# A change to a kernel

A Trainium2 kernel in raw Bass for eight cores. Each change is traced through the code before it is run; then its result is given, and at the end why.

## The inputs

From the reference program:

~~~python
kernel_name = 'mk_xattn_seq_d2_seqx_r8_94ce6d'
~~~

The reference program's inputs, by name, type and shape, before any split over the cores:

~~~text
x: float32 [4, 256, 256]
ctx_2048: float32 [4, 256, 256]
mask_BxS2_bf1: bool [4, 256]
L0_xattn_Wq: float32 [256, 256]
L0_xattn_Wk: float32 [256, 256]
L0_xattn_Wv: float32 [256, 256]
L0_xattn_Wo: float32 [256, 256]
L0_xattn_ln_gamma: float32 [256]
L0_xattn_ln_beta: float32 [256]
L0_xattn_gate: float32 [1]
L1_xattn_ln1_scale: float32 [256]
L1_xattn_ln1_offset: float32 [256]
L1_xattn_wq1: float32 [256, 2048]
L1_xattn_bq1: float32 [2048]
L1_xattn_wk1: float32 [256, 2048]
L1_xattn_bk1: float32 [2048]
L1_xattn_wv1: float32 [256, 2048]
L1_xattn_bv1: float32 [2048]
L1_xattn_wo1: float32 [2048, 256]
L1_xattn_bo1: float32 [256]
L1_xattn_bias_k1: float32 [1, 1, 16, 128]
L1_xattn_bias_v1: float32 [1, 1, 16, 128]
L1_xattn_ln2_scale: float32 [256]
L1_xattn_ln2_offset: float32 [256]
L1_xattn_wq2: float32 [256, 2048]
L1_xattn_bq2: float32 [2048]
L1_xattn_wk2: float32 [256, 2048]
L1_xattn_bk2: float32 [2048]
L1_xattn_wv2: float32 [256, 2048]
L1_xattn_bv2: float32 [2048]
L1_xattn_wo2: float32 [2048, 256]
L1_xattn_bo2: float32 [256]
L1_xattn_bias_k2: float32 [1, 1, 16, 128]
L1_xattn_bias_v2: float32 [1, 1, 16, 128]
L1_xattn_ln_mlp_scale: float32 [256]
L1_xattn_ln_mlp_offset: float32 [256]
L1_xattn_w_fc1: float32 [256, 1024]
L1_xattn_b_fc1: float32 [1024]
L1_xattn_w_fc2: float32 [1024, 256]
L1_xattn_b_fc2: float32 [256]
~~~

## The kernel

This version passes the check below. Parts that the changes do not touch are left out, as marked.

~~~python
from contextlib import ExitStack
import numpy as np
import concourse.bass as bass
from concourse import mybir
from concourse.alu_op_type import AluOpType as ALU
ACT = mybir.ActivationFunctionType
F32 = mybir.dt.float32
F32R = mybir.dt.float32r
U8 = mybir.dt.uint8
AX_X = mybir.AxisListType.X
P = 128
CORES = 8
BATCH, SEQ, HID = 4, 256, 256
QH = BATCH * SEQ // CORES // P
assert QH == 1
KT = HID // P
TT = SEQ // P
HEADS = 16
EPS = 1e-5
HD0 = HID // HEADS
SLOT0 = 32
HT0 = P // HD0
G0_PAIR = SLOT0 // HD0
# ... lines 24 to 26 left out
LAYERS = 2
HD = 128
SCALE = float(HD) ** -0.5
QUAD = 4
QW = QUAD * HD
QUADS = LAYERS * HEADS // QUAD
LQ = HEADS // QUAD
PAIRS = LAYERS * HEADS // 2
LP = HEADS // 2
TOK = SEQ + 1
KW = SEQ + 2
FF = 1024
FT = FF // P
WARM_UP = 10
VSLOTS = 4
PT_SLOTS = 4
WSLOTS = 2
W2_AT, W2_PARTS = 10, 4
C_LN = 0
NORMS = 4
C_GATE = C_LN + NORMS * 2 * KT
C_B1 = C_GATE + 1
C_OWN = C_B1 + FT
C_BQ = C_OWN + G0_PAIR
C_BK = C_BQ + LAYERS * HEADS
C_BIASK = C_BK + LAYERS * HEADS
C_BIASV = C_BIASK + LAYERS * HEADS
C_END = C_BIASV + LAYERS * HEADS
G0 = HEADS // 2
V, K, Q, A = "V", "K", "Q", "A"
GATED_FILL = {1: [(V, 0, 0)], 2: [(V, 0, 1)], 3: [(K, 0)], 4: [(K, 1)], 5: [(V, 1, 0)], 6: [(V, 1, 1)], 7: [(K, 2)],
              8: [(K, 3)], 9: [(V, 2, 0)]}
END_FILL = [
# ... lines 60 to 63 left out
STEP_FILL = {
# ... lines 65 to 67 left out
BETA_AT = {2: -8, 3: -5, 4: 0, 5: 1, 6: 7, 7: 9}
GATED_AT = -(G0 + 3)
ACT_HI = {-12: [(V, 0, 0), (V, 0, 1)], -10: [(K, 0, 0), (K, 0, 1)], -9: [(V, 1, 0)], -8: [(V, 1, 1)],
# ... lines 71 to 75 left out
POOL_LO = {-12: [(V, 0, 1)], -10: [(K, 0, 0), (K, 0, 1)], -9: [(V, 1, 0)],
# ... lines 77 to 95 left out
RING = projection_order()
RING_AT = {item: i for i, item in enumerate(RING)}
RING_BANKS = 3
def build_program(nc, x_rows, x_t, ctx_rows, ctx_t, mask_rows, cols, ident_in, w0q, w0k, w0v, w0o,
                  wv, wk, wq, wo, bv_rows, out_rows, w1, w2, out):
    with ExitStack() as ctx:
        def sb(name, shape, dt=F32, on=ctx):
            return on.enter_context(nc.sbuf_tensor(name, shape, dt))
        def sem(name):
            return ctx.enter_context(nc.semaphore(name))
        sc = ctx.enter_context(nc.psum_tensor("sc", [P, 2, 512], F32))
        pt_ps = ctx.enter_context(nc.psum_tensor("pt_ps", [P, 512], F32))
        a_ps = ctx.enter_context(nc.psum_tensor("a_ps", [P, 512], F32))
        o_ps = ctx.enter_context(nc.psum_tensor("o_ps", [P, 512], F32))
        ring = [ctx.enter_context(nc.psum_tensor(f"ring{i}", [P, 512], F32)) for i in range(RING_BANKS)]
        def ring_bank(item):
            return ring[RING_AT[item] % RING_BANKS]
        prm = sb("prm", [P, C_END])
        ident = sb("ident", [P, P])
        x = sb("x", [P, HID])
        xb = sb("xb", [P, HID])
        xn = sb("xn", [P, HID])
        zero, eps = sb("zero", [P, P]), sb("eps", [P, 1])
        hT = sb("hT", [P, KT, P])
        rows_b = sb("rows_b", [P, LAYERS + 1, HID])
        ln_st, ln_mv = sb("ln_st", [P, TT, 6]), sb("ln_mv", [P, TT, 2])
        ln_sd, ln_rstd = sb("ln_sd", [P, TT]), sb("ln_rstd", [P, TT])
        ct_raw = sb("ct_raw", [P, KT, SEQ])
        ctxH, ctxL = sb("ctxH", [P, KT, SEQ], F32R), sb("ctxL", [P, KT, SEQ], F32R)
        unread = sb("unread", [P, 2 * NORMS])
        told = sb("told", [P, 2])
        nb, sm, rs = sb("nb", [P, 2, 2]), sb("sm", [P, 2, 2]), sb("rs", [P, 2, 2])
        pr = sb("pr", [P, 2, 2, KW])
        pt = sb("pt", [P, PT_SLOTS, 512])
        wv_raw, wk_raw, wq_raw = [sb(n, [P, 2, KT * QW]) for n in ("wv_raw", "wk_raw", "wq_raw")]
        wo_raw = sb("wo_raw", [P, QUAD * HID])
        wvH, wvL = sb("wvH", [P, WSLOTS, KT, QW], F32R), sb("wvL", [P, WSLOTS, KT, QW], F32R)
# ... lines 133 to 136 left out
        beta_rows = nc.dram_tensor("beta_rows", (QUADS, QW), F32).ap()
# ... lines 138 to 141 left out
        kH, kL = sb("kH", [P, VSLOTS, QUAD, KW], F32R), sb("kL", [P, VSLOTS, QUAD, KW], F32R)
        v = sb("v", [P, VSLOTS, TT, QW])
        a_last = sb("a_last", [P, 2, P])
        aH, aL = sb("aH", [P, 2, 2, P], F32R), sb("aL", [P, 2, 2, P], F32R)
        gated = ctx.enter_context(ExitStack())
        rows_in = gated.enter_context(ExitStack())
        c_rows, c_n = sb("c_rows", [P, TT, HID], F32, rows_in), sb("c_n", [P, TT, HID], F32, rows_in)
        rows_in.close()
        s0 = sb("s0", [P, 2, 2, SEQ], F32, gated)
        xt_raw = sb("xt_raw", [P, KT, P], F32, gated)
        anT = sb("anT", [P, KT, SEQ], F32, gated)
        w0q_s, w0k_s, w0v_s = [sb(n, [P, KT, HID], F32, gated) for n in ("w0q_s", "w0k_s", "w0v_s")]
        w0o_s = sb("w0o_s", [P, NG0, HID], F32, gated)
        q0mH, q0mL = [sb(n, [P, G0_PAIR, KT * P], F32R, gated) for n in ("q0mH", "q0mL")]
        k0H, k0L = [sb(n, [P, KT, SEQ], F32R, gated) for n in ("k0H", "k0L")]
        v0p = sb("v0p", [P, TT, HEADS, SLOT0], F32, gated)
        mask8, maskb = sb("mask8", [P, SEQ], U8, gated), sb("maskb", [P, SEQ], F32, gated)
        a0 = sb("a0", [P, NG0, P], F32, gated)
        gated.close()
        w1_s = sb("w1_s", [P, KT, FF])
        w2_s, w2H, w2L = sb("w2_s", [P, FT, HID]), sb("w2H", [P, FT, HID], F32R), sb("w2L", [P, FT, HID], F32R)
        gel = wq_raw[:, 0].rearrange("p (f q) -> p f q", q=P)
        gelH, gelL = [t[:, 0].rearrange("p k (f q) -> p (k f) q", q=P) for t in (wvH, wvL)]
        res = sb("res", [P, HID])
        d_crows = sem("d_crows")
        d_xt, d_w0q, d_prm, d_ident, d_w0k, d_w0v, d_w0o = [
            sem("d_" + n) for n in ("xt", "w0q", "prm", "ident", "w0k", "w0v", "w0o")]
        d_ct, d_mask, d_x, d_rows, d_w1, d_w2, d_out = [
            sem("d_" + n) for n in ("ct", "mask", "x", "rows", "w1", "w2", "out")]
        d_wv, d_wk, d_wq, d_beta = [[sem(f"d_{n}{i}") for i in range(2)] for n in ("wv", "wk", "wq", "beta")]
        d_bv, d_rows_out = sem("d_bv"), sem("d_rows_out")
        d_wo = [sem(f"d_wo{h}") for h in range(2)]
        c_hi, c_lo = sem("c_hi"), sem("c_lo")
        wv_hi, wv_lo, wk_hi, wk_lo = [
            [sem(f"{n}{i}") for i in range(WSLOTS)] for n in ("wv_hi", "wv_lo", "wk_hi", "wk_lo")]
        wo_hi, wo_lo = sem("wo_hi"), sem("wo_lo")
        beta_done, kb_diff, kb_scaled, kb_hi, kb_lo, kb_in = [
            sem(n) for n in ("beta_done", "kb_diff", "kb_scaled", "kb_hi", "kb_lo", "kb_in")]
        ln_stat, ln_agg, ln_dev, ln_rs, ln_xn, ln_tr, ln_aff = [
            sem(n) for n in ("ln_stat", "ln_agg", "ln_dev", "ln_rs", "ln_xn", "ln_tr", "ln_aff")]
        consts = sem("consts")
        q0_mm, q0m_hi, q0m_lo, k0_mm, k0_hi, k0_lo, v0_mm, v0_zero, v0_cp = [
            sem(n) for n in ("q0_mm", "q0m_hi", "q0m_lo", "k0_mm", "k0_hi", "k0_lo",
                             "v0_mm", "v0_zero", "v0_cp")]
        mask_s, mask_ready, gate_t, a0_cp, o0_mm = [
            sem(n) for n in ("mask_s", "mask_ready", "gate_t", "a0_cp", "o0_mm")]
# ... lines 188 to 194 left out
        as_f32 = lambda ap: ap.bitcast(F32)
        def w2_part(tile, i):
            f = FT // W2_PARTS
            return tile[:, i * f:(i + 1) * f, :]
        def context_bank(kt):
            return (ring_bank("LN0"), pt_ps)[kt]
        def gated_head(k, h):
            return k // 2 * HG0 + k % 2 + 2 * h
        def three_passes(pe, dst, lhs, rhs, first, last):
            pe.matmul(dst, lhs[0], rhs[0], start=first, stop=False)
            pe.matmul(dst, lhs[0], rhs[1], start=False, stop=False)
            return pe.matmul(dst, lhs[1], rhs[0], start=False, stop=last)
# ... lines 207 to 220 left out
        def split_count(n, halves):
            return n // WSLOTS * 2 + halves
        def heads_bank(p, h):
            hh = h if p == PAIRS - 1 else p % 2 * 2 + h
            return (ring_bank((A, p)) if p == PAIRS - 1 else a_ps)[:, hh * P:(hh + 1) * P]
        def half(ap, h):
            return ap[:, h * 512:(h + 1) * 512]
        def flat(ap):
            return ap.rearrange("p a b -> p (a b)")
        block = ctx.enter_context(nc.Block())
        @block.sync
        def _(sp):
            def load_wv(n):
                if n >= 2:
                    sp.wait_ge(wv_hi[(n - 2) % WSLOTS], split_count(n - 2, 2))
                    sp.wait_ge(wv_lo[(n - 2) % WSLOTS], split_count(n - 2, 2))
                sp.dma_start(wv_raw[:, n % 2, :], wv[n]).then_inc(d_wv[n % 2], 16)
            def load_wk(n):
                if n >= 2:
                    sp.wait_ge(wk_hi[(n - 2) % WSLOTS], split_count(n - 2, 2))
                    sp.wait_ge(wk_lo[(n - 2) % WSLOTS], split_count(n - 2, 2))
                sp.dma_start(wk_raw[:, n % 2, :], wk[n]).then_inc(d_wk[n % 2], 16)
            def load_beta(n):
                if n >= 2:
                    sp.wait_ge(v_add, TT * (n - 2) + TT)
                if n == 0:
                    sp.wait_ge(d_rows_out, 16)
                src = beta_rows[n]
                sp.dma_start(beta[:, n % 2, :], bass.AP(tensor=src.tensor, offset=src.offset,
                                                        ap=[[0, P], [1, QW]])).then_inc(d_beta[n % 2], 16)
            def load_wq(n):
                if n >= 2:
                    sp.wait_ge(q_mm, 2 * (n - 2) + 2)
                sp.dma_start(wq_raw[:, n % 2, :], wq[n]).then_inc(d_wq[n % 2], 16)
            def load_wo(n, h):
                if n >= 1:
                    sp.wait_ge(wo_hi, 2 * n + h - 1)
                    sp.wait_ge(wo_lo, 2 * n + h - 1)
                sp.dma_start(half(wo_raw, h), half(wo[n], h)).then_inc(d_wo[h], 16)
            def load_x():
                sp.dma_start(x[:, :], x_rows).then_inc(d_x, 16)
            def load_rows():
                sp.dma_start(flat(rows_b[:, :, :]), bass.AP(tensor=out_rows.tensor, offset=out_rows.offset,
                                                            ap=[[0, P], [1, (LAYERS + 1) * HID]])).then_inc(d_rows, 16)
            def load_w1():
                sp.wait_ge(x_add, 1)
                sp.dma_start(flat(w1_s[:, :, :]), w1).then_inc(d_w1, 16)
            def load_w2():
                sp.wait_ge(x_add, 1)
                sp.dma_start(flat(w2_s[:, :, :]), w2).then_inc(d_w2, 16)
            sp.dma_start(flat(c_rows[:, :, :]), ctx_rows).then_inc(d_crows, 16)
            sp.dma_start(ident[:, :], ident_in).then_inc(d_ident, 16)
            sp.dma_start(flat(bv_s[:, :, :]), bv_rows).then_inc(d_bv, 16)
            sp.dma_start(prm[:, :], cols).then_inc(d_prm, 16)
            sp.dma_start(mask8[:, :], mask_rows).then_inc(d_mask, 16)
            sp.dma_start(flat(xt_raw[:, :, :]), x_t).then_inc(d_xt, 16)
            sp.dma_start(flat(w0q_s[:, :, :]), w0q).then_inc(d_w0q, 16)
            sp.dma_start(flat(w0k_s[:, :, :]), w0k).then_inc(d_w0k, 16)
            sp.dma_start(flat(w0v_s[:, :, :]), w0v).then_inc(d_w0v, 16)
            sp.dma_start(flat(ct_raw[:, :, :]), ctx_t).then_inc(d_ct, 16)
            sp.wait_ge(beta_done, 1)
            sp.dma_start(beta_rows, beta_s[:, :]).then_inc(d_rows_out, 16)
            load_wv(0)
            load_wk(0)
            load_wv(1)
            load_beta(0)
            load_wk(1)
            load_beta(1)
            sp.dma_start(flat(w0o_s[:, :, :]), w0o).then_inc(d_w0o, 16)
            done_at = {item[:2]: step for step in sorted(POOL_LO) for item in POOL_LO[step]}
            later = [(2 * (n - 1) + h, load_wo, n, h) for n in range(1, QUADS) for h in range(2)]
            for n in range(2, QUADS):
                later += [(done_at[V, n - 2], load_wv, n), (BETA_AT[n], load_beta, n),
                          (done_at[K, n - 2], load_wk, n), (2 * (n - 2) - 1, load_wq, n)]
            later += [(-8, load_wq, 0), (-6, load_wq, 1), (-5, load_wo, 0, 0), (-5, load_wo, 0, 1)]
            later += [(7.5, load_w2), (9, load_w1), (-7.5, load_x), (-4.5, load_rows)]
            for step, load, *quad in sorted(later, key=lambda entry: entry[0]):
                load(*quad)
            sp.wait_ge(f2_add, 1)
            sp.dma_start(out, res[:, :]).then_inc(d_out, 16)
            sp.wait_ge(d_out, 16)
        @block.tensor
        def _(pe):
            def take_bank(item):
                i = RING_AT[item]
                if i >= RING_BANKS:
                    pe.wait_ge(*released(RING[i - RING_BANKS]))
                return ring_bank(item)
            def norm_transposes(i):
                pe.wait_ge(ln_xn, TT + i)
                for kt in range(KT):
                    mm = pe.transpose(pt_ps[:, kt * P:(kt + 1) * P], xn[:, kt * P:(kt + 1) * P], ident[:, :])
                mm.then_inc(ln_tr, 1)
            def project_v(n, tt):
                dst = take_bank((V, n, tt))
                pe.wait_ge(wv_lo[n % WSLOTS], split_count(n, 2))
                for kt in range(KT):
                    t = slice(tt * P, (tt + 1) * P)
                    w = n % WSLOTS
                    mm = three_passes(pe, dst[:, :], (ctxH[:, kt, t], ctxL[:, kt, t]),
                                      (wvH[:, w, kt, :], wvL[:, w, kt, :]), kt == 0, kt == KT - 1)
                mm.then_inc(v_mm, 1)
            def project_k(p):
                dst = take_bank((K, p))
                n = p // 2
                pe.wait_ge(wk_lo[n % WSLOTS], split_count(n, 2))
                for h in range(2):
                    for kt in range(KT):
                        c = (p % 2 * 2 + h) * HD
                        mm = three_passes(pe, dst[:, h * SEQ:(h + 1) * SEQ],
                                          (wkH[:, n % WSLOTS, kt, c:c + HD], wkL[:, n % WSLOTS, kt, c:c + HD]),
                                          (ctxH[:, kt, :], ctxL[:, kt, :]), kt == 0, kt == KT - 1)
                mm.then_inc(k_mm, 1)
            def project_q(p):
                dst = take_bank((Q, p))
                n = p // 2
                pe.wait_ge(d_wq[n % 2], 16 * (n // 2 + 1))
                pe.wait_ge(ln_aff, KT * (p // LP + 2))
                for h in range(2):
                    for kt in range(KT):
                        c = kt * QW + (p % 2 * 2 + h) * HD
                        mm = pe.matmul(dst[:, h * P:(h + 1) * P], wq_raw[:, n % 2, c:c + HD], hT[:, kt, :],
                                       start=kt == 0, stop=kt == KT - 1)
                mm.then_inc(q_mm, 1)
            def fill(items):
                for item in items:
                    if item[0] == V:
                        project_v(*item[1:])
                    else:
                        project_k(*item[1:])
            def keep_warm(products):
                for _ in range(products):
                    pe.matmul(sc[:, 0, 0:P], zero[:, :], zero[:, :], start=True, stop=True)
            pe.wait_ge(consts, 1)
            keep_warm(WARM_UP)
            pe.wait_ge(d_ident, 16)
            for tt in range(TT):
                pe.wait_ge(ln_xn, tt + 1)
                for kt in range(KT):
                    mm = pe.transpose(context_bank(kt)[:, tt * P:(tt + 1) * P], c_n[:, tt, kt * P:(kt + 1) * P],
                                      ident[:, :])
            mm.then_inc(ln_tr, 1)
            pe.wait_ge(d_xt, 16)
            pe.wait_ge(d_w0q, 16)
            for t in range(KT):
                for kt in range(KT):
                    mm = pe.matmul(ring_bank("Q0")[:, t * P:(t + 1) * P], w0q_s[:, kt, t * P:(t + 1) * P],
                                   xt_raw[:, kt, :], start=kt == 0, stop=kt == KT - 1)
            mm.then_inc(q0_mm, 1)
            def gated_keys(t):
                if t == 0:
                    pe.wait_ge(d_w0k, 16)
                    pe.wait_ge(ln_aff, KT)
                else:
                    pe.wait_ge(k0_lo, t)
                for kt in range(KT):
                    mm = pe.matmul(ring_bank("K0")[:, t * SEQ:(t + 1) * SEQ], w0k_s[:, kt, t * P:(t + 1) * P],
                                   anT[:, kt, :], start=kt == 0, stop=kt == KT - 1)
                mm.then_inc(k0_mm, 1)
            def gated_rows():
                dst = a_ps
                pe.wait_ge(d_w0v, 16)
                for tt in range(TT):
                    for kt in range(KT):
                        mm = pe.matmul(dst[:, tt * HID:(tt + 1) * HID], anT[:, kt, tt * P:(tt + 1) * P],
                                       w0v_s[:, kt, :], start=kt == 0, stop=kt == KT - 1)
                mm.then_inc(v0_mm, 1)
            def transposes(s):
                pe.wait_ge(s_norm, s + 1)
                if s >= 1:
                    pe.wait_ge(pt_cp, s)
                for h in range(2):
                    for tt in range(TT):
                        c = (h * TT + tt) * P
                        mm = pe.transpose(pt_ps[:, c:c + P], pr[:, s % 2, h, tt * P:(tt + 1) * P], ident[:, :])
                mm.then_inc(t_mm, 1)
            def gated_scores(k):
                if k == 0:
                    pe.wait_ge(q0m_lo, G0_PAIR)
                else:
                    pe.wait_ge(s_max, k)
# ... lines 402 to 424 left out
            def gated_output(g):
                if g == 0:
                    pe.wait_ge(d_w0o, 16)
                pe.wait_ge(a0_cp, g + 1)
                mm = pe.matmul(o_ps[:, 0:HID], a0[:, g, :], w0o_s[:, g, :], start=g == 0, stop=g == NG0 - 1)
                if g == NG0 - 1:
                    mm.then_inc(o0_mm, 1)
            gated_keys(0)
            gated_rows()
            for k in range(G0 + 2):
                if k >= 2:
                    transposes(k - 2)
                if k == 1:
                    gated_keys(1)
                    gated_scores(k)
                    pe.wait_ge(c_lo, 1)
                fill(GATED_FILL.get(k, []))
                if k < G0 and k != 1:
# ... lines 443 to 463 left out
            def values(p):
                n = p // 2
                pe.wait_ge(pt_cp, G0 + p + 1)
                pe.wait_ge(v_add, TT * n + TT)
                if p == 0:
                    pe.wait_ge(a0_cp, NG0)
# ... lines 470 to 544 left out
            keep_warm(4)
            pe.wait_ge(d_w1, 16)
            for i in range(FT // 2):
                dst = take_bank(("F", i))
# ... lines 549 to 564 left out
        def _(act):
            def norm_affine(i, kt, dst, src):
                act.wait_ge(ln_tr, i + 1)
                c = C_LN + i * 2 * KT + kt
                act.activation(dst, src, ACT.Identity, bias=prm[:, c + KT:c + KT + 1],
                               scale=prm[:, c:c + 1]).then_inc(ln_aff, 1)
            def gated_keys_hi(t):
                act.wait_ge(k0_mm, t + 1)
                act.activation(k0H[:, t, :], ring_bank("K0")[:, t * SEQ:(t + 1) * SEQ], ACT.Copy).then_inc(k0_hi, 1)
            def load_table(func, i):
                act.activation(unread[:, i:i + 1], eps[:, :], func)
            def norm_deviation(i):
                tiles = TT if i == 0 else 1
                act.wait_ge(ln_agg, TT + i)
                act.activation(ln_sd[:, 0:tiles], ln_mv[:, 0:tiles, 1], ACT.Sqrt,
                               bias=eps[:, :]).then_inc(ln_dev, 1)
            def splits_hi(step):
                for kind, n, h in ACT_HI.get(step, []):
                    raw, hi, loaded, done, used = {
                        V: (wv_raw, wvH, d_wv, wv_hi, v_mm), K: (wk_raw, wkH, d_wk, wk_hi, k_mm)}[kind]
                    act.wait_ge(loaded[n % 2], 16 * (n // 2 + 1))
                    if n >= WSLOTS:
                        act.wait_ge(used, 2 * (n - WSLOTS) + 2)
                    act.activation(half(flat(hi[:, n % WSLOTS]), h), half(raw[:, n % 2, :], h),
                                   ACT.Copy).then_inc(done[n % WSLOTS], 1)
            def exponentials(s, src, scale, width):
                act.wait_ge(s_max, s + 1)
                if s >= 2:
                    act.wait_ge(t_mm, s - 1)
                    act.wait_ge(s_rs, s - 1)
                for h in range(2):
                    e = act.activation(pr[:, s % 2, h, 0:width], src[:, h, 0:width], ACT.Exp,
                                       bias=nb[:, s % 2, h:h + 1], scale=scale, accum_out=sm[:, s % 2, h:h + 1])
                e.then_inc(s_exp, 1)
            def copy_transposed(s):
                act.wait_ge(t_mm, s + 1)
                if s >= PT_SLOTS:
                    act.wait_ge(pv_mm, s - PT_SLOTS + 1)
                act.activation(pt[:, s % PT_SLOTS, :], pt_ps[:, :], ACT.Copy).then_inc(pt_cp, 1)
            def key_hi(p):
                act.wait_ge(k_mm, p + 1)
                n = p // 2
                if n >= VSLOTS:
                    act.wait_ge(s_mm, G0 + 2 * (n - VSLOTS) + 2)
                act.activation(kH[:, n % VSLOTS, p % 2 * 2:p % 2 * 2 + 2, 0:SEQ],
                               ring_bank((K, p))[:, :].rearrange("p (h t) -> p h t", h=2),
                               ACT.Copy, scale=SCALE).then_inc(k_hi, 1)
            def query_hi(p):
                act.wait_ge(q_mm, p + 1)
                if p >= 2:
                    act.wait_ge(s_mm, G0 + p - 1)
                for h in range(2):
                    c = C_BQ + 2 * p + h
                    act.activation(qH[:, p % 2, h, :], ring_bank((Q, p))[:, h * P:(h + 1) * P], ACT.Identity,
                                   bias=prm[:, c:c + 1]).then_inc(q_hi, 1)
            def values_hi(p):
                act.wait_ge(pv_mm, G0 + p + 1)
                if p >= 2:
                    act.wait_ge(o_mm, p - 1)
                for h in range(2):
                    c = C_BIASV + 2 * p + h
                    dst = aH[:, p % 2, h, :] if p < PAIRS - 1 else a_last[:, h, :]
                    act.activation(dst, heads_bank(p, h), ACT.Identity, bias=prm[:, c:c + 1]).then_inc(a_hi, 1)
            def fill_hi(items):
                for item in items:
                    if item[0] == K:
                        key_hi(item[1])
            act.wait_ge(consts, 2)
            load_table(ACT.Sqrt, 0)
            norm_deviation(0)
            load_table(ACT.Exp, 1)
            act.wait_ge(d_prm, 16)
            act.activation(prm[:, C_GATE:C_GATE + 1], prm[:, C_GATE:C_GATE + 1], ACT.Tanh).then_inc(gate_t, 1)
            act.wait_ge(kb_scaled, 1)
            act.activation(kbH[:, :], kb_s[:, :], ACT.Copy).then_inc(kb_hi, 1)
            norm_affine(0, 0, anT[:, 0, :], context_bank(0)[:, 0:SEQ])
            act.wait_ge(d_ct, 16)
            for kt in range(KT):
                act.activation(ctxH[:, kt, :], ct_raw[:, kt, :], ACT.Copy).then_inc(c_hi, 1)
            gated_keys_hi(0)
            splits_hi(GATED_AT - 1)
            for k in range(G0 + 3):
                if k >= 4 and k % 2 == 0:
                    g = (k - 4) // 2
                    act.wait_ge(pv_mm, k - 2)
                    act.activation(a0[:, g, :], a_ps[:, g * P:(g + 1) * P], ACT.Copy).then_inc(a0_cp, 1)
                if 2 <= k < G0 + 2:
                    copy_transposed(k - 2)
                if k == 1:
                    gated_keys_hi(1)
                fill_hi(GATED_FILL.get(k - 1, []))
                splits_hi(GATED_AT + k)
# ... lines 657 to 696 left out
            for f in range(FT):
                act.wait_ge(f1_mm, f // 2 + 1)
                act.activation(gel[:, f, :], ring_bank(("F", f // 2))[:, f % 2 * P:(f % 2 + 1) * P], ACT.Gelu,
                               bias=prm[:, C_B1 + f:C_B1 + f + 1]).then_inc(f1_gelu, 1)
        @block.vector
        def _(dve):
            def norm(i, srcs, dsts, done):
                for t, src in enumerate(srcs):
                    if i == 0:
                        dve.wait_ge(d_crows, 16)
                    dve.bn_stats(ln_st[:, t, :], src).then_inc(ln_stat, 1)
                dve.wait_ge(ln_stat, done + len(srcs))
                for t in range(len(srcs)):
                    dve.bn_aggr(ln_mv[:, t, :], ln_st[:, t, :]).then_inc(ln_agg, 1)
                t = len(srcs)
                dve.wait_ge(ln_dev, i + 1)
                dve.reciprocal(ln_rstd[:, 0:t], ln_sd[:, 0:t]).then_inc(ln_rs, 1)
                dve.wait_ge(ln_rs, i + 1)
                for t, (src, dst) in enumerate(zip(srcs, dsts)):
                    dve.tensor_scalar(dst, src, ln_mv[:, t, 0:1], ln_rstd[:, t:t + 1],
                                      ALU.subtract, ALU.mult).then_inc(ln_xn, 1)
            def maxima(p):
                s = G0 + p
                dve.wait_ge(s_mm, s + 1)
                dve.wait_ge(s_exp, s - 1)
                dve.tensor_reduce(nb[:, s % 2, :], sc[:, :, 0:TOK], AX_X, ALU.max, negate=True).then_inc(s_max, 1)
            def normalise(s):
                dve.wait_ge(s_exp, s + 1)
                dve.reciprocal(rs[:, s % 2, :], sm[:, s % 2, :]).then_inc(s_rs, 1)
                dve.wait_ge(s_rs, s + 1)
                for h in range(2):
                    t = dve.tensor_scalar(pr[:, s % 2, h, 0:SEQ], pr[:, s % 2, h, 0:SEQ],
                                          rs[:, s % 2, h:h + 1], None, ALU.mult, ALU.add, accum_out=told[:, h:h + 1])
                t.then_inc(s_norm, 1)
            def value_add(n, tt):
                dve.wait_ge(v_mm, TT * n + tt + 1)
                dve.wait_ge(d_beta[n % 2], 16 * (n // 2 + 1))
                if n >= VSLOTS:
                    dve.wait_ge(pv_mm, G0 + 2 * (n - VSLOTS) + 2)
                dve.tensor_tensor(v[:, n % VSLOTS, tt, :], ring_bank((V, n, tt))[:, :], beta[:, n % 2, :],
                                  ALU.add).then_inc(v_add, 1)
            def key_lo(p):
                n = p // 2
                dve.wait_ge(k_hi, p + 1)
                hh = p % 2 * 2
                dve.scalar_tensor_tensor(kL[:, n % VSLOTS, hh:hh + 2, 0:SEQ],
                                         ring_bank((K, p))[:, :].rearrange("p (h t) -> p h t", h=2), SCALE,
                                         as_f32(kH[:, n % VSLOTS, hh:hh + 2, 0:SEQ]),
                                         ALU.mult, ALU.subtract).then_inc(k_lo, 1)
            def query_lo(p):
                dve.wait_ge(q_hi, 2 * p + 2)
                for h in range(2):
                    c = C_BQ + 2 * p + h
                    dve.scalar_tensor_tensor(qL[:, p % 2, h, :], ring_bank((Q, p))[:, h * P:(h + 1) * P],
                                             prm[:, c:c + 1], as_f32(qH[:, p % 2, h, :]),
                                             ALU.add, ALU.subtract).then_inc(q_lo, 1)
            def values_lo(p):
                dve.wait_ge(a_hi, 2 * p + 2)
                for h in range(2):
                    c, hh = C_BIASV + 2 * p + h, p % 2 * 2 + h
                    dve.scalar_tensor_tensor(aL[:, p % 2, h, :], a_ps[:, hh * P:(hh + 1) * P], prm[:, c:c + 1],
                                             as_f32(aH[:, p % 2, h, :]), ALU.add, ALU.subtract).then_inc(a_lo, 1)
            def split_wo_hi(n, h):
                dve.wait_ge(d_wo[h], 16 * (n + 1))
                if n >= 2:
                    dve.wait_ge(o_mm, 2 * (n - 2) + 2)
                dve.tensor_copy(half(flat(woH[:, n % 2]), h), half(wo_raw[:, :], h)).then_inc(wo_hi, 1)
            def fill_lo(items):
                for item in items:
                    if item[0] == V:
                        value_add(*item[1:])
                    else:
                        key_lo(item[1])
            def mask_queries():
                src = ring_bank("Q0")[:, 0:KT * P]
                for i in range(G0_PAIR):
                    dve.tensor_scalar(q0mH[:, i, :], src, prm[:, C_OWN + i:C_OWN + i + 1], None,
                                      ALU.mult).then_inc(q0m_hi, 1)
                for i in range(G0_PAIR):
                    dve.wait_ge(q0m_hi, i + 1)
                    dve.scalar_tensor_tensor(q0mL[:, i, :], src, prm[:, C_OWN + i:C_OWN + i + 1],
                                             as_f32(q0mH[:, i, :]), ALU.mult, ALU.subtract).then_inc(q0m_lo, 1)
            def gated_keys_lo(t):
                dve.wait_ge(k0_hi, t + 1)
                dve.tensor_tensor(k0L[:, t, :], ring_bank("K0")[:, t * SEQ:(t + 1) * SEQ], as_f32(k0H[:, t, :]),
                                  ALU.subtract).then_inc(k0_lo, 1)
            def gated_values_copy():
                dve.wait_ge(v0_zero, 1)
                dve.wait_ge(v0_mm, 1)
                dve.tensor_copy(v0p[:, :, :, 0:HD0].rearrange("p t h d -> p (t h) d"),
                                a_ps[:, :].rearrange("p (n d) -> p n d", d=HD0)).then_inc(v0_cp, 1)
            def gated_maxima(k):
                dve.wait_ge(s_mm, k + 1)
                if k >= 2:
                    dve.wait_ge(s_exp, k - 1)
                for h in range(2):
                    t = dve.tensor_tensor_reduce(
                        out=s0[:, k % 2, h, :], in0=sc[:, h, 0:SEQ], in1=maskb[:, :],
                        scale=-1.0, scalar=3.0e38, op0=ALU.add, op1=ALU.min, accum_out=nb[:, k % 2, h:h + 1])
                t.then_inc(s_max, 1)
            dve.memset(zero[:, :], 0.0).then_inc(consts, 1)
            dve.memset(eps[:, :], EPS).then_inc(consts, 1)
            norm(0, [c_rows[:, t, :] for t in range(TT)], [c_n[:, t, :] for t in range(TT)], 0)
            dve.wait_ge(d_prm, 16)
            dve.wait_ge(ln_tr, 1)
            dve.tensor_scalar(anT[:, 1, :], context_bank(1)[:, 0:SEQ], prm[:, C_LN + 1:C_LN + 2],
                              prm[:, C_LN + KT + 1:C_LN + KT + 2], ALU.mult, ALU.add).then_inc(ln_aff, 1)
            dve.wait_ge(d_mask, 16)
            dve.tensor_copy(maskb[:, :], mask8[:, :]).then_inc(mask_s, 1)
            dve.wait_ge(mask_s, 1)
            dve.tensor_scalar(maskb[:, :], maskb[:, :], 1.0, 3.0e38, ALU.subtract, ALU.mult).then_inc(mask_s, 1)
            dve.wait_ge(mask_s, 2)
            dve.tensor_scalar(maskb[:, :], maskb[:, :], 10.0, None, ALU.mult).then_inc(mask_ready, 1)
            dve.wait_ge(mask_ready, 1)
            dve.wait_ge(q0_mm, 1)
            mask_queries()
            gated_keys_lo(0)
            gated_maxima(0)
            dve.wait_ge(wv_hi[0], 1)
            dve.tensor_tensor(half(flat(wvL[:, 0]), 0), half(wv_raw[:, 0, :], 0), as_f32(half(flat(wvH[:, 0]), 0)),
                              ALU.subtract).then_inc(wv_lo[0], 1)
            gated_values_copy()
            for k in range(G0):
                if k >= 1:
                    gated_maxima(k)
                fill_lo(GATED_FILL.get(k - 1, []))
                if k == 1:
                    gated_keys_lo(1)
                normalise(k)
            for k in range(G0 - 1, G0 + 2):
                fill_lo(GATED_FILL.get(k, []))
            fill_lo(END_FILL[0]["values"])
            dve.wait_ge(d_x, 16)
            dve.wait_ge(gate_t, 1)
            for l in range(LAYERS):
                first, last = l * LP, (l + 1) * LP - 1
                if l == 0:
                    dve.wait_ge(o0_mm, 1)
                    dve.scalar_tensor_tensor(x[:, :], o_ps[:, 0:HID], prm[:, C_GATE:C_GATE + 1], x[:, :],
                                             ALU.mult, ALU.add).then_inc(x_add, 1)
                else:
                    dve.wait_ge(o_mm, l * LP)
                    dve.wait_ge(xb_add, l)
                    dve.tensor_tensor(x[:, :], o_ps[:, 0:HID], xb[:, :], ALU.add).then_inc(x_add, 1)
                dve.wait_ge(x_add, l + 1)
                norm(l + 1, [x[:, :]], [xn[:, :]], TT + l)
# ... lines 843 to 845 left out
                for p in range(first, min(last + 2, PAIRS - 2)):
# ... lines 847 to 858 left out
                    if W2_AT <= p < W2_AT + W2_PARTS:
                        i = p - W2_AT
                        dve.wait_ge(d_w2, 16)
                        dve.tensor_copy(w2_part(w2H, i), w2_part(w2_s, i)).then_inc(w2_hi, 1)
                    if p == last + 1:
# ... lines 864 to 881 left out
            for kt in range(KT):
                dve.tensor_scalar(hT[:, kt, :], pt_ps[:, kt * P:(kt + 1) * P],
                                  prm[:, c + kt:c + kt + 1], prm[:, c + KT + kt:c + KT + kt + 1],
                                  ALU.mult, ALU.add).then_inc(ln_aff, 1)
            dve.wait_ge(d_rows, 16)
            dve.tensor_tensor(xb[:, :], o_ps[:, 0:HID], rows_b[:, LAYERS, :], ALU.add).then_inc(xb_add, 1)
            for i in range(FT // 2):
                f = slice(2 * i, 2 * i + 2)
                dve.wait_ge(f1_gelu, 2 * i + 2)
                dve.tensor_copy(gelH[:, f, :], gel[:, f, :]).then_inc(gel_hi, 1)
                dve.wait_ge(gel_hi, i + 1)
                dve.tensor_tensor(gelL[:, f, :], gel[:, f, :], as_f32(gelH[:, f, :]), ALU.subtract).then_inc(gel_lo, 1)
            dve.wait_ge(xb_add, LAYERS + 1)
            dve.wait_ge(f2_mm, 1)
            dve.tensor_tensor(res[:, :], o_ps[:, 0:HID], xb[:, :], ALU.add).then_inc(f2_add, 1)
        @block.gpsimd
        def _(pool):
            def key_bias(n):
                if n >= VSLOTS:
                    pool.wait_ge(s_mm, G0 + 2 * (n - VSLOTS) + 2)
                for dst, src in ((kH, kbH), (kL, kbL)):
                    t = pool.tensor_scalar(dst[:, n % VSLOTS, :, SEQ:KW],
                                           as_f32(src[:, n * QUAD:(n + 1) * QUAD]).unsqueeze(2).to_broadcast(
                                               [P, QUAD, KW - SEQ]), 1.0, 1.0, ALU.mult, ALU.mult)
                t.then_inc(kb_in, 1)
            def splits_lo(step):
                for kind, n, h in POOL_LO.get(step, []):
                    raw, hi, lo, ready, done = {
                        V: (wv_raw, wvH, wvL, wv_hi, wv_lo), K: (wk_raw, wkH, wkL, wk_hi, wk_lo)}[kind]
                    pool.wait_ge(ready[n % WSLOTS], split_count(n, h + 1))
                    pool.tensor_tensor(half(flat(lo[:, n % WSLOTS]), h), half(raw[:, n % 2, :], h),
                                       as_f32(half(flat(hi[:, n % WSLOTS]), h)),
                                       ALU.subtract).then_inc(done[n % WSLOTS], 1)
            def split_wo_lo(n, h):
                pool.wait_ge(wo_hi, 2 * n + h + 1)
                if n >= 2:
                    pool.wait_ge(o_mm, 2 * (n - 2) + 2)
                pool.tensor_tensor(half(flat(woL[:, n % 2]), h), half(wo_raw[:, :], h),
                                   as_f32(half(flat(woH[:, n % 2]), h)), ALU.subtract).then_inc(wo_lo, 1)
            pool.memset(v0p[:, :, :, :], 0.0).then_inc(v0_zero, 1)
            pool.wait_ge(d_bv, 16)
            pool.tensor_tensor(beta_s[:, :], bv_s[:, 0, :], bv_s[:, 1, :], ALU.subtract).then_inc(beta_done, 1)
            pool.wait_ge(d_prm, 16)
            pool.tensor_tensor(kb_d[:, :], prm[:, C_BIASK:C_BIASK + LAYERS * HEADS],
                               prm[:, C_BK:C_BK + LAYERS * HEADS], ALU.subtract).then_inc(kb_diff, 1)
            pool.wait_ge(kb_diff, 1)
            pool.tensor_scalar(kb_s[:, :], kb_d[:, :], SCALE, 1.0, ALU.mult, ALU.mult).then_inc(kb_scaled, 1)
            pool.wait_ge(kb_hi, 1)
            pool.tensor_tensor(kbL[:, :], kb_s[:, :], as_f32(kbH[:, :]), ALU.subtract).then_inc(kb_lo, 1)
            pool.wait_ge(c_hi, KT)
            pool.tensor_tensor(ctxL[:, :, :], ct_raw[:, :, :], as_f32(ctxH[:, :, :]), ALU.subtract).then_inc(c_lo, 1)
            splits_lo(GATED_AT - 1)
            for k in range(-GATED_AT):
                splits_lo(GATED_AT + k)
                if k == 2:
                    pool.wait_ge(kb_lo, 1)
                    for n in range(VSLOTS):
                        key_bias(n)
            pool.wait_ge(d_rows, 16)
            for l in range(LAYERS):
                for p in range(l * LP, (l + 1) * LP):
                    if p < PAIRS - 1:
                        split_wo_lo(p // 2, p % 2)
                    if p % LP == 0:
                        pool.wait_ge(x_add, l + 1)
                        pool.tensor_tensor(xb[:, :], x[:, :], rows_b[:, l, :], ALU.add).then_inc(xb_add, 1)
                    splits_lo(p)
                    if W2_AT <= p < W2_AT + W2_PARTS:
                        i = p - W2_AT
                        pool.wait_ge(w2_hi, i + 1)
                        pool.tensor_tensor(w2_part(w2L, i), w2_part(w2_s, i), as_f32(w2_part(w2H, i)),
                                           ALU.subtract).then_inc(w2_lo, 1)
                    if p % 2 == 1 and VSLOTS <= p // 2 + VSLOTS < QUADS:
                        key_bias(p // 2 + VSLOTS)
def _by_partition(a):
    n = a.shape[0] // P
    return a.reshape(n, P, a.shape[1]).transpose(1, 0, 2).reshape(P, -1)
# ... lines 959 to 962 left out
    cols = []
# ... lines 964 to 972 left out
    cols = np.concatenate(cols, axis=1)
    assert cols.shape == (P, C_END)
    w0o = np.zeros((HG0, SLOT0, NG0, HID), np.float32)
    w0o[:, :HD0] = f["L0_xattn_Wo"].T.reshape(NG0, HG0, HD0, HID).transpose(1, 2, 0, 3)
    def quads(name):
        w = np.stack(layer(name)).reshape(LAYERS, KT, P, LQ, QW)
        return w.transpose(0, 3, 2, 1, 4).reshape(QUADS, P, KT * QW)
# ... lines 980 to 993 left out
        rows = f["x"][b, q * P:(q + 1) * P]
        mask = f["mask_BxS2_bf1"][b:b + 1].view(np.uint8)
# ... lines 996 to 999 left out
def kernel(**inputs):
    import concourse.bacc as bacc
    from concourse.bass_utils import run_bass_kernel_spmd
    nc = bacc.Bacc("TRN2", target_bir_lowering=False, num_devices=CORES)
    maps = _layout(inputs)
    args = {name: nc.dram_tensor(name, a.shape, mybir.dt.from_np(a.dtype), kind="ExternalInput").ap()
            for name, a in maps[0].items()}
    out = nc.dram_tensor("out", (P, HID), F32, kind="ExternalOutput").ap()
    build_program(nc, **args, out=out)
    r = run_bass_kernel_spmd(nc, maps, core_ids=list(range(CORES)))
    return np.stack([r.results[c]["out"] for c in range(CORES)]).reshape(BATCH, SEQ, HID)
~~~

## The check

Each version is built for the chip and then run in the instruction-level simulator with its race detector on. The run must end, and the outputs must be finite and agree with the reference within bounds. A version can fail by a data race, a semaphore race, a deadlock, NaN or inf, wrong values, a read of memory that it has not written, or a refusal by the build. The simulator fills memory that was never written with NaN and refuses most reads of bytes that still belong to an earlier tile.

## Change 1, to the kernel above

~~~diff
--- before.py
+++ after.py
@@ -120,7 +120,6 @@
         rows_b = sb("rows_b", [P, LAYERS + 1, HID])
         ln_st, ln_mv = sb("ln_st", [P, TT, 6]), sb("ln_mv", [P, TT, 2])
         ln_sd, ln_rstd = sb("ln_sd", [P, TT]), sb("ln_rstd", [P, TT])
-        ct_raw = sb("ct_raw", [P, KT, SEQ])
         ctxH, ctxL = sb("ctxH", [P, KT, SEQ], F32R), sb("ctxL", [P, KT, SEQ], F32R)
         unread = sb("unread", [P, 2 * NORMS])
         told = sb("told", [P, 2])
@@ -148,7 +147,7 @@
         c_rows, c_n = sb("c_rows", [P, TT, HID], F32, rows_in), sb("c_n", [P, TT, HID], F32, rows_in)
         rows_in.close()
         s0 = sb("s0", [P, 2, 2, SEQ], F32, gated)
-        xt_raw = sb("xt_raw", [P, KT, P], F32, gated)
+        xt = sb("xt", [P, KT, P], F32, gated)
         anT = sb("anT", [P, KT, SEQ], F32, gated)
         w0q_s, w0k_s, w0v_s = [sb(n, [P, KT, HID], F32, gated) for n in ("w0q_s", "w0k_s", "w0v_s")]
         w0o_s = sb("w0o_s", [P, NG0, HID], F32, gated)
@@ -163,11 +162,11 @@
         gel = wq_raw[:, 0].rearrange("p (f q) -> p f q", q=P)
         gelH, gelL = [t[:, 0].rearrange("p k (f q) -> p (k f) q", q=P) for t in (wvH, wvL)]
         res = sb("res", [P, HID])
-        d_crows = sem("d_crows")
-        d_xt, d_w0q, d_prm, d_ident, d_w0k, d_w0v, d_w0o = [
-            sem("d_" + n) for n in ("xt", "w0q", "prm", "ident", "w0k", "w0v", "w0o")]
-        d_ct, d_mask, d_x, d_rows, d_w1, d_w2, d_out = [
-            sem("d_" + n) for n in ("ct", "mask", "x", "rows", "w1", "w2", "out")]
+        d_crows, d_w0q, d_prm, d_w0k, d_w0v, d_w0o = [
+            sem("d_" + n) for n in ("crows", "w0q", "prm", "w0k", "w0v", "w0o")]
+        d_mask, d_x, d_rows, d_w1, d_w2, d_out = [
+            sem("d_" + n) for n in ("mask", "x", "rows", "w1", "w2", "out")]
+        ident_in_place, c_tr, x_tr, x_cp = [sem(n) for n in ("ident_in_place", "c_tr", "x_tr", "x_cp")]
         d_wv, d_wk, d_wq, d_beta = [[sem(f"d_{n}{i}") for i in range(2)] for n in ("wv", "wk", "wq", "beta")]
         d_bv, d_rows_out = sem("d_bv"), sem("d_rows_out")
         d_wo = [sem(f"d_wo{h}") for h in range(2)]
@@ -257,8 +256,6 @@
                     sp.wait_ge(wo_hi, 2 * n + h - 1)
                     sp.wait_ge(wo_lo, 2 * n + h - 1)
                 sp.dma_start(half(wo_raw, h), half(wo[n], h)).then_inc(d_wo[h], 16)
-            def load_x():
-                sp.dma_start(x[:, :], x_rows).then_inc(d_x, 16)
             def load_rows():
                 sp.dma_start(flat(rows_b[:, :, :]), bass.AP(tensor=out_rows.tensor, offset=out_rows.offset,
                                                             ap=[[0, P], [1, (LAYERS + 1) * HID]])).then_inc(d_rows, 16)
@@ -269,18 +266,16 @@
                 sp.wait_ge(x_add, 1)
                 sp.dma_start(flat(w2_s[:, :, :]), w2).then_inc(d_w2, 16)
             sp.dma_start(flat(c_rows[:, :, :]), ctx_rows).then_inc(d_crows, 16)
-            sp.dma_start(ident[:, :], ident_in).then_inc(d_ident, 16)
+            sp.dma_start(flat(w0q_s[:, :, :]), w0q).then_inc(d_w0q, 16)
+            sp.dma_start(x[:, :], x_rows).then_inc(d_x, 16)
+            sp.dma_start(prm[:, :], cols).then_inc(d_prm, 16)
             sp.dma_start(flat(bv_s[:, :, :]), bv_rows).then_inc(d_bv, 16)
-            sp.dma_start(prm[:, :], cols).then_inc(d_prm, 16)
+            sp.dma_start(flat(w0k_s[:, :, :]), w0k).then_inc(d_w0k, 16)
             sp.dma_start(mask8[:, :], mask_rows).then_inc(d_mask, 16)
-            sp.dma_start(flat(xt_raw[:, :, :]), x_t).then_inc(d_xt, 16)
-            sp.dma_start(flat(w0q_s[:, :, :]), w0q).then_inc(d_w0q, 16)
-            sp.dma_start(flat(w0k_s[:, :, :]), w0k).then_inc(d_w0k, 16)
             sp.dma_start(flat(w0v_s[:, :, :]), w0v).then_inc(d_w0v, 16)
-            sp.dma_start(flat(ct_raw[:, :, :]), ctx_t).then_inc(d_ct, 16)
+            load_wv(0)
             sp.wait_ge(beta_done, 1)
             sp.dma_start(beta_rows, beta_s[:, :]).then_inc(d_rows_out, 16)
-            load_wv(0)
             load_wk(0)
             load_wv(1)
             load_beta(0)
@@ -293,7 +288,7 @@
                 later += [(done_at[V, n - 2], load_wv, n), (BETA_AT[n], load_beta, n),
                           (done_at[K, n - 2], load_wk, n), (2 * (n - 2) - 1, load_wq, n)]
             later += [(-8, load_wq, 0), (-6, load_wq, 1), (-5, load_wo, 0, 0), (-5, load_wo, 0, 1)]
-            later += [(7.5, load_w2), (9, load_w1), (-7.5, load_x), (-4.5, load_rows)]
+            later += [(5, load_w2), (7, load_w1), (-4.5, load_rows)]
             for step, load, *quad in sorted(later, key=lambda entry: entry[0]):
                 load(*quad)
             sp.wait_ge(f2_add, 1)
@@ -353,19 +348,29 @@
                     pe.matmul(sc[:, 0, 0:P], zero[:, :], zero[:, :], start=True, stop=True)
             pe.wait_ge(consts, 1)
             keep_warm(WARM_UP)
-            pe.wait_ge(d_ident, 16)
+            pe.wait_ge(ident_in_place, 1)
+            pe.wait_ge(d_crows, 16)
+            for kt in range(KT):
+                for tt in range(TT):
+                    c = kt * SEQ + tt * P
+                    mm = pe.transpose(o_ps[:, c:c + P], c_rows[:, tt, kt * P:(kt + 1) * P], ident[:, :])
+            mm.then_inc(c_tr, 1)
+            pe.wait_ge(d_x, 16)
+            for kt in range(KT):
+                mm = pe.transpose(sc[:, 1, kt * P:(kt + 1) * P], x[:, kt * P:(kt + 1) * P], ident[:, :])
+            mm.then_inc(x_tr, 1)
             for tt in range(TT):
                 pe.wait_ge(ln_xn, tt + 1)
                 for kt in range(KT):
                     mm = pe.transpose(context_bank(kt)[:, tt * P:(tt + 1) * P], c_n[:, tt, kt * P:(kt + 1) * P],
                                       ident[:, :])
             mm.then_inc(ln_tr, 1)
-            pe.wait_ge(d_xt, 16)
+            pe.wait_ge(x_cp, 1)
             pe.wait_ge(d_w0q, 16)
             for t in range(KT):
                 for kt in range(KT):
                     mm = pe.matmul(ring_bank("Q0")[:, t * P:(t + 1) * P], w0q_s[:, kt, t * P:(t + 1) * P],
-                                   xt_raw[:, kt, :], start=kt == 0, stop=kt == KT - 1)
+                                   xt[:, kt, :], start=kt == 0, stop=kt == KT - 1)
             mm.then_inc(q0_mm, 1)
             def gated_keys(t):
                 if t == 0:
@@ -635,13 +640,16 @@
             load_table(ACT.Exp, 1)
             act.wait_ge(d_prm, 16)
             act.activation(prm[:, C_GATE:C_GATE + 1], prm[:, C_GATE:C_GATE + 1], ACT.Tanh).then_inc(gate_t, 1)
+            act.wait_ge(c_tr, 1)
+            act.activation(flat(ctxH[:, :, :]), o_ps[:, :], ACT.Copy).then_inc(c_hi, 1)
+            norm_affine(0, 0, anT[:, 0, :], context_bank(0)[:, 0:SEQ])
+            act.wait_ge(q0_mm, 1)
+            for i in range(G0_PAIR):
+                act.activation(q0mH[:, i, :], ring_bank("Q0")[:, 0:KT * P], ACT.Copy,
+                               scale=prm[:, C_OWN + i:C_OWN + i + 1]).then_inc(q0m_hi, 1)
+            gated_keys_hi(0)
             act.wait_ge(kb_scaled, 1)
             act.activation(kbH[:, :], kb_s[:, :], ACT.Copy).then_inc(kb_hi, 1)
-            norm_affine(0, 0, anT[:, 0, :], context_bank(0)[:, 0:SEQ])
-            act.wait_ge(d_ct, 16)
-            for kt in range(KT):
-                act.activation(ctxH[:, kt, :], ct_raw[:, kt, :], ACT.Copy).then_inc(c_hi, 1)
-            gated_keys_hi(0)
             splits_hi(GATED_AT - 1)
             for k in range(G0 + 3):
                 if k >= 4 and k % 2 == 0:
@@ -770,9 +778,6 @@
             def mask_queries():
                 src = ring_bank("Q0")[:, 0:KT * P]
                 for i in range(G0_PAIR):
-                    dve.tensor_scalar(q0mH[:, i, :], src, prm[:, C_OWN + i:C_OWN + i + 1], None,
-                                      ALU.mult).then_inc(q0m_hi, 1)
-                for i in range(G0_PAIR):
                     dve.wait_ge(q0m_hi, i + 1)
                     dve.scalar_tensor_tensor(q0mL[:, i, :], src, prm[:, C_OWN + i:C_OWN + i + 1],
                                              as_f32(q0mH[:, i, :]), ALU.mult, ALU.subtract).then_inc(q0m_lo, 1)
@@ -797,24 +802,22 @@
             dve.memset(zero[:, :], 0.0).then_inc(consts, 1)
             dve.memset(eps[:, :], EPS).then_inc(consts, 1)
             norm(0, [c_rows[:, t, :] for t in range(TT)], [c_n[:, t, :] for t in range(TT)], 0)
+            dve.wait_ge(x_tr, 1)
+            dve.tensor_copy(flat(xt[:, :, :]), sc[:, 1, 0:KT * P]).then_inc(x_cp, 1)
             dve.wait_ge(d_prm, 16)
             dve.wait_ge(ln_tr, 1)
             dve.tensor_scalar(anT[:, 1, :], context_bank(1)[:, 0:SEQ], prm[:, C_LN + 1:C_LN + 2],
                               prm[:, C_LN + KT + 1:C_LN + KT + 2], ALU.mult, ALU.add).then_inc(ln_aff, 1)
-            dve.wait_ge(d_mask, 16)
-            dve.tensor_copy(maskb[:, :], mask8[:, :]).then_inc(mask_s, 1)
-            dve.wait_ge(mask_s, 1)
-            dve.tensor_scalar(maskb[:, :], maskb[:, :], 1.0, 3.0e38, ALU.subtract, ALU.mult).then_inc(mask_s, 1)
-            dve.wait_ge(mask_s, 2)
-            dve.tensor_scalar(maskb[:, :], maskb[:, :], 10.0, None, ALU.mult).then_inc(mask_ready, 1)
-            dve.wait_ge(mask_ready, 1)
-            dve.wait_ge(q0_mm, 1)
+            dve.wait_ge(c_hi, 1)
+            dve.tensor_tensor(flat(ctxL[:, :, :]), o_ps[:, :], as_f32(flat(ctxH[:, :, :])),
+                              ALU.subtract).then_inc(c_lo, 1)
             mask_queries()
             gated_keys_lo(0)
-            gated_maxima(0)
             dve.wait_ge(wv_hi[0], 1)
             dve.tensor_tensor(half(flat(wvL[:, 0]), 0), half(wv_raw[:, 0, :], 0), as_f32(half(flat(wvH[:, 0]), 0)),
                               ALU.subtract).then_inc(wv_lo[0], 1)
+            dve.wait_ge(mask_ready, 1)
+            gated_maxima(0)
             gated_values_copy()
             for k in range(G0):
                 if k >= 1:
@@ -826,7 +829,6 @@
             for k in range(G0 - 1, G0 + 2):
                 fill_lo(GATED_FILL.get(k, []))
             fill_lo(END_FILL[0]["values"])
-            dve.wait_ge(d_x, 16)
             dve.wait_ge(gate_t, 1)
             for l in range(LAYERS):
                 first, last = l * LP, (l + 1) * LP - 1
@@ -918,9 +920,18 @@
                     pool.wait_ge(o_mm, 2 * (n - 2) + 2)
                 pool.tensor_tensor(half(flat(woL[:, n % 2]), h), half(wo_raw[:, :], h),
                                    as_f32(half(flat(woH[:, n % 2]), h)), ALU.subtract).then_inc(wo_lo, 1)
+            pool.wait_ge(consts, 1)
+            pool.affine_select(ident[:, :], zero[:, :], [[-1, P]], ALU.not_equal, 1.0, base=0,
+                               channel_multiplier=1).then_inc(ident_in_place, 1)
             pool.memset(v0p[:, :, :, :], 0.0).then_inc(v0_zero, 1)
             pool.wait_ge(d_bv, 16)
             pool.tensor_tensor(beta_s[:, :], bv_s[:, 0, :], bv_s[:, 1, :], ALU.subtract).then_inc(beta_done, 1)
+            pool.wait_ge(d_mask, 16)
+            pool.tensor_copy(maskb[:, :], mask8[:, :]).then_inc(mask_s, 1)
+            pool.wait_ge(mask_s, 1)
+            pool.tensor_scalar(maskb[:, :], maskb[:, :], 1.0, 3.0e38, ALU.subtract, ALU.mult).then_inc(mask_s, 1)
+            pool.wait_ge(mask_s, 2)
+            pool.tensor_scalar(maskb[:, :], maskb[:, :], 10.0, None, ALU.mult).then_inc(mask_ready, 1)
             pool.wait_ge(d_prm, 16)
             pool.tensor_tensor(kb_d[:, :], prm[:, C_BIASK:C_BIASK + LAYERS * HEADS],
                                prm[:, C_BK:C_BK + LAYERS * HEADS], ALU.subtract).then_inc(kb_diff, 1)
@@ -928,8 +939,6 @@
             pool.tensor_scalar(kb_s[:, :], kb_d[:, :], SCALE, 1.0, ALU.mult, ALU.mult).then_inc(kb_scaled, 1)
             pool.wait_ge(kb_hi, 1)
             pool.tensor_tensor(kbL[:, :], kb_s[:, :], as_f32(kbH[:, :]), ALU.subtract).then_inc(kb_lo, 1)
-            pool.wait_ge(c_hi, KT)
-            pool.tensor_tensor(ctxL[:, :, :], ct_raw[:, :, :], as_f32(ctxH[:, :, :]), ALU.subtract).then_inc(c_lo, 1)
             splits_lo(GATED_AT - 1)
             for k in range(-GATED_AT):
                 splits_lo(GATED_AT + k)
~~~

### Trace

1. The diff, in order.
 - `ct_raw` goes, and `xt_raw` becomes `xt`, `[P, KT, P]`, in `gated`.
 - `d_xt`, `d_ident` and `d_ct` go. `ident_in_place`, `c_tr`, `x_tr` and `x_cp` arrive.
 - SP: x loads early, `load_wv(0)` precedes the `beta_done` wait, and w2/w1 move to steps 5 and 7.
 - PE: context transposes into `o_ps`, x transposes into `sc[:, 1]`, and Q0 reads `xt`.
 - ACT: `ctxH` from `o_ps` (`c_hi` once), two `q0mH` writes from the Q0 bank, and `kbH` later.
 - DVE: `q0mH` writes removed, `xt` copy and `ctxL` added, `gated_maxima(0)` later, and the `d_x` and `q0_mm` waits dropped.
 - Pool: `ident` by `affine_select`, the three mask steps, and no `ctxL`.

2. SBUF overlays. `c_rows` and `c_n` take 2048 B each and close before `s0`, which needs 2*2*256*4 = 4096 B. If freed space is reused in order, `s0` covers exactly both and `xt` lies above them. Does the new PE read of `c_rows` meet an `s0` write? `gated_maxima(0)` comes after DVE's `dve.wait_ge(c_hi, 1)`, and ACT reached `c_hi` through `act.wait_ge(c_tr, 1)`. That orders the read. SBUF use shrinks by 2048 B.

3. Identity. `pool.wait_ge(consts, 1)` follows the memset of `zero`, the first of two in-order DVE increments. The affine value is p - j. `not_equal` keeps 0 off the diagonal and fills 1.0 where p = j. PE waits `ident_in_place` before its first transpose. Operands are SBUF fp32, with no PSUM on Pool.

4. Context transposes. c = kt*256 + tt*128 gives 0, 128, 256, 384, so one full bank of 512 fp32 is written. Block (kt, tt) holds features kt*128.. by tokens tt*128.., and the flat `ctxH` has the same `[KT, SEQ]` order. `_layout` is partly left out, so equality of `ctx_t` with the transposed `ctx_rows` cannot be read directly, but the subscripts fit. ACT reads `o_ps` after `c_tr`, and DVE reads it only after `c_hi` reaches 1, from ACT's single instruction. The two readers of that bank are therefore ordered. PE's later `gated_output(0)` follows `pe.wait_ge(c_lo, 1)` at k == 1.

5. x path. PE waits `d_x`, writes `sc[:, 1, 0:256]` and signals `x_tr`; DVE copies to `xt` and signals `x_cp`; PE waits `x_cp` before Q0. Warm-up writes bank 0 of `sc`, a different bank. The removed `dve.wait_ge(d_x, 16)` is replaced through `d_x` -> PE -> `x_tr` -> DVE. The later in-place write of `x` follows the PE read by the same semaphore.

6. Could the startup wait in a circle? PE issues the x transposes before waiting `ln_xn`, and DVE finishes `norm(0)` before waiting `x_tr`. PE then does the `c_n` transposes (`ln_tr`) before waiting `x_cp`. ACT's deviation needs only `ln_agg`. Next DVE waits `ln_tr`, then `c_hi`, and ACT reaches `c_hi` after `d_prm` and `c_tr`. Neither needs a later DVE step.

7. Second startup part. ACT: `norm_affine` after `ln_tr`, then `q0_mm`, then `q0m_hi` 1 and 2. DVE: `q0m_lo` 1 and 2. `gated_keys(0)` needs `ln_aff` 2, one each from ACT and DVE, both already issued. ACT then waits `kb_scaled`; Pool reaches it after `d_bv`, `d_mask` and `d_prm`, all issued by SP before `sp.wait_ge(beta_done, 1)`. Then `wv_hi[0]` comes at step -12, its DMA also ahead of that wait. `gated_maxima(0)` needs `q0m_lo` 2 on PE, which precedes it on DVE. Progress is complete.

8. Mask on Pool. Each in-place step waits: `mask_s` 1, `mask_s` 2, then `mask_ready`. Those waits also cover the Q7 ordering. DVE waits `mask_ready` before using `maskb`, and arithmetic is unchanged. The single-operation `tensor_scalar` with `None` is a new Pool form among the printed Pool lines; nothing printed shows it refused.

9. The moved Q0 split, with its neighbours. ACT issues, for i = 0 and 1:
 `act.activation(q0mH[:, i, :], ring_bank("Q0")[:, 0:KT * P], ... ).then_inc(q0m_hi, 1)`.
 DVE, for i = 0, does `dve.wait_ge(q0m_hi, i + 1)`, a wait for 1, and then reads `src = ring_bank("Q0")[:, 0:KT * P]`.
 Is ACT finished with that bank at value 1? No: value 1 means only i = 0 is complete. ACT's i = 1 instruction follows at once and reads the same 256 columns on all 128 partitions. DVE's i = 0 read has no wait on `q0m_hi` 2, and ACT has no wait on `q0m_lo`. The two reads are unordered.

10. Does read against read count? No bytes are changed, so as a plain data hazard it is harmless. The Trainium skill's PSUM page, however, includes two reads by ScalarE and VectorE in the collision on one bank and quadrant, with wrong data to the readers. Before the change both loops ran on DVE, so no second engine existed. Elsewhere the kernel keeps such pairs apart: `query_lo` waits `q_hi, 2 * p + 2`, both ACT halves; `values_lo` waits `a_hi, 2 * p + 2`; `context_bank` gives ACT and DVE separate banks.

11. Is overlap reachable in time? DVE's preceding work is the 512-column `ctxL` subtraction, which can be done while ACT is in `norm_affine` or waiting `q0_mm`. Then DVE is parked on `q0m_hi` 1 and starts as ACT starts i = 1, each over 256 columns. Overlap is likely, not merely conceivable.

12. Legality of the new ACT forms. The scale is a `[P, 1]` column of `prm`, loaded under `d_prm`; the output is SBUF F32R, as for `ctxH` earlier. The scalarE page admits per-partition scale. PE reads `q0mH` after `q0m_lo` 2, which follows `q0m_hi` 2.

13. w2/w1 loads at 5 and 7. Both keep `sp.wait_ge(x_add, 1)`, and `x_add` 1 follows `o0_mm`, after all users of the gated tensors, among them PE work, ACT's `a0` copies, and Pool's mask steps via `mask_ready`. The moved loads wait on nothing later than step 0. Index sorting is by step only.

14. Ring reuse of Q0 depends on `released`, which is left out; a `q0m_lo` wait would cover ACT's reads through DVE. The `q0_mm` wait dropped on DVE is implied by `q0m_hi`. `c_hi` now totals 1 and its printed waiter asks 1.

15. Weighing. Startup order, layout and overlays hold on the printed lines. The single fault is the unordered ACT i = 1 read against the DVE i = 0 read of the Q0 bank. It would be met early, at the first attention layer, as a PSUM bank conflict. The doubt is whether the check reports two reads as one; if it does not, the version likely passes. The forecast is a bank conflict at `mask_queries`.

Verdict before the run: it fails with a data race (chance of passing: 42 in 100).

### Result

The version failed with a data race.

~~~text
PsumBankConflict: PSUM bank conflict (core 0): DVE READ(ring0) and the earlier Activation READ(ring0) both use PSUM bank 5, partitions 0-31, and nothing orders them: the earlier instruction is Activation instruction #8 and engine DVE is only synchronized with Activation instructions through #7.
Prior Instruction I-1445 : ACT Activation out=[dt.float32r@q0mH_set+256:[[512, 128], [1, 256]]] in=[dt.float32@ring0_set:[[512, 128], [1, 256]], 0, dt.float32@prm_set+26:[[155, 128], [1, 1]], 0] func=ActivationFunctionType.Copy  update:S[q0m_hi]++1
Current Instruction I-1956 : DVE TensorScalarPtr wait:S[q0m_hi]>=1 out=[dt.float32r@q0mL_set:[[512, 128], [1, 256]]] in=[dt.float32@ring0_set:[[512, 128], [1, 256]], dt.float32@prm_set+25:[[155, 128], [1, 1]], dt.float32@q0mH_set:[[512, 128], [1, 256]]] op0=AluOpType.mult reverse0=False op1=AluOpType.subtract reverse1=False apply_transpose=False is_tensor_scalar_addr=False is_scalar_tensor_tensor=True is_tensor_tensor_scan=False negate_second_output=False  update:S[q0m_lo]++1
~~~

## Trying a fix

Steps 9 and 10 found it: Activation instruction #8 is the i = 1 read of `ring0` (bank 5), while DVE's first read waits for `q0m_hi` 1, known only through #7. `mask_queries` must wait for both ACT reads, as `query_lo` does.

~~~diff
--- before.py
+++ after.py
@@ -779,5 +779,5 @@
                 src = ring_bank("Q0")[:, 0:KT * P]
                 for i in range(G0_PAIR):
-                    dve.wait_ge(q0m_hi, i + 1)
+                    dve.wait_ge(q0m_hi, G0_PAIR)
                     dve.scalar_tensor_tensor(q0mL[:, i, :], src, prm[:, C_OWN + i:C_OWN + i + 1],
                                              as_f32(q0mH[:, i, :]), ALU.mult, ALU.subtract).then_inc(q0m_lo, 1)
~~~

With `G0_PAIR` = 2, DVE's first read of the Q0 bank follows both ACT reads. ACT needs only `q0_mm` and `prm` for them, never `q0m_lo`, so no circle of waits forms, and no count or space changes. ACT's next read is in the K0 bank. What remains is a second fault hidden so far, in the left-out `released` lines, the overlays or the `affine_select`; that is the smaller risk. Chance of passing: 85 in 100.

The patched version passed the check.

The run confirms that waiting for both counts of `q0m_hi` before DVE's first read is enough for the check; the patched version was not run on a chip. The patch cures the fault and keeps the whole change. It gives up only the overlap of ACT's second copy with DVE's first subtraction, which was the conflict itself. The wait repeats in the second pass, where it adds nothing.

## Why change 1 failed

The deciding rule is that two reads of one PSUM bank and quadrant by different engines conflict when nothing keeps them from happening at the same time; it comes from the Trainium skill's PSUM page. Before the change both `q0mH` writes were DVE instructions on one in-order queue, so no second engine read the bank there. By that page an overlap on a chip raises `PSUM_COLLISION` and mostly gives the readers wrong data, so a chip would be harmed whenever the reads overlap; not run.

The trace in hindsight. The forecast was right, and step 9 decided it; step 10 added the rule that read against read counts. The doubt in step 15, whether the check reports two reads as one, is settled: it does. Step 8's doubt about the Pool `tensor_scalar` with `None` is settled for the check, since the patched version keeps it. Step 4 left open whether `ctx_t` equals the transposed rows, since `_layout` is partly left out; the patched version keeps the transposes too, so that doubt is settled for the check. Step 14 rested on the left-out `released`. Step 11's view that overlap is likely in time is an estimate, not run.

To carry over. When one of two loops over a shared PSUM bank moves to another engine, check that every access by one engine is ordered with every access by the other to the same bank and quadrant, even if both sides only read. A wait for the item that is consumed does not order the mover's later reads; here a wait for the mover's last read does.
